# Layer-3 hand-offs: order of the projection bank readers, and the release of the score-scatter buffers

A Trainium2 kernel in raw Bass, reviewed for correctness before it was run.

## The reference

~~~python
import numpy as np
import jax
import jax.numpy as jnp
def _softmax(x, axis=-1):
    return jax.nn.softmax(x, axis=axis)
def _gelu(x):
    return jax.nn.gelu(x, approximate=True)
def _silu(x):
    return jax.nn.silu(x)
def _sigmoid(x):
    return jax.nn.sigmoid(x)
def _layernorm(x, axis=-1, eps=1e-05):
    m = jnp.mean(x, axis=axis, keepdims=True)
    v = jnp.var(x, axis=axis, keepdims=True)
    return (x - m) / jnp.sqrt(v + eps)
def _scatter_add(tgt, idx, src, axis=0):
    return tgt.at[idx].add(src)
def _segment_sum(src, seg, n):
    return jax.ops.segment_sum(src, seg, n)
kernel_name = 'mk_adj_resnorm_d4_adj_r2_3e4c7f'
def setup_inputs(seed: int=0):
    np.random.seed(seed)
    _w = jnp.asarray
    def _rec_inputs():
        import jax
        import jax.numpy as jnp
        _gk = jax.random.key(seed)
        x = -0.003407 + 1.001 * jax.random.normal(jax.random.fold_in(_gk, 1), (512, 128), jnp.float32)
        _w = (1.0 + jnp.arange(512, dtype=jnp.float32)) ** (-0.5)
        _w = _w / _w.mean()
        _pij = jnp.clip(0.015625 * _w[:, None] * _w[None, :], 0.0, 1.0)
        _a = jax.random.uniform(jax.random.fold_in(_gk, 2), (512, 512)) < _pij
        adj = _a.astype(jnp.int32)
        return (x, adj)
    x, adj = _rec_inputs()
    def _L0_gnn_setup():
        import jax, jax.numpy as jnp
        import numpy as np
        N = 512
        H = 128
        key = jax.random.key(seed)
        k1, k2, k3, k4, k5, k6, k7 = jax.random.split(key, 7)
        s = 1.0 / np.sqrt(H)
        node_features = jax.random.normal(k1, (N, H), dtype=jnp.float32)
        adjacency_matrix = jax.random.randint(k2, (N, N), 0, 2, dtype=jnp.int32)
        edge_table = jax.random.normal(k3, (N * N, H), dtype=jnp.float32)
        w_ih = jax.random.uniform(k4, (3 * H, H), minval=-s, maxval=s, dtype=jnp.float32)
        w_hh = jax.random.uniform(k5, (3 * H, H), minval=-s, maxval=s, dtype=jnp.float32)
        b_ih = jax.random.uniform(k6, (3 * H,), minval=-s, maxval=s, dtype=jnp.float32)
        b_hh = jax.random.uniform(k7, (3 * H,), minval=-s, maxval=s, dtype=jnp.float32)
        return {'node_features': node_features, 'adjacency_matrix': adjacency_matrix, 'edge_table': edge_table, 'w_ih': w_ih, 'w_hh': w_hh, 'b_ih': b_ih, 'b_hh': b_hh}
    _L0_gnn_all = _L0_gnn_setup()
    _L0_gnn_in = {k: v for k, v in _L0_gnn_all.items() if k in ('edge_table', 'w_ih', 'w_hh', 'b_ih', 'b_hh')}
    del _L0_gnn_all
    def _L1_gnn_setup():
        import jax, jax.numpy as jnp
        import numpy as np
        N, D_IN, D_OUT = (4096, 128, 128)
        NEG_BIG = 1000000.0
        key = jax.random.key(seed)
        ks = jax.random.split(key, 9)
        s_in = 1.0 / np.sqrt(D_IN)
        s_out = 1.0 / np.sqrt(D_OUT)
        return {'H': jax.random.normal(ks[0], (N, D_IN), dtype=jnp.float32), 'adj': jax.random.randint(ks[1], (N, N), 0, 2, dtype=jnp.int32), 'Wq': jax.random.normal(ks[2], (D_IN, D_OUT), dtype=jnp.float32) * s_in, 'Wk': jax.random.normal(ks[3], (D_IN, D_OUT), dtype=jnp.float32) * s_in, 'Wv': jax.random.normal(ks[4], (D_IN, D_OUT), dtype=jnp.float32) * s_in, 'W1': jax.random.normal(ks[5], (D_OUT, D_OUT), dtype=jnp.float32) * s_out, 'b1': jnp.zeros((D_OUT,), dtype=jnp.float32), 'W2': jax.random.normal(ks[6], (D_OUT, D_OUT), dtype=jnp.float32) * s_out, 'b2': jnp.zeros((D_OUT,), dtype=jnp.float32)}
    _L1_gnn_all = _L1_gnn_setup()
    _L1_gnn_in = {k: v for k, v in _L1_gnn_all.items() if k in ('Wq', 'Wk', 'Wv', 'W1', 'b1', 'W2', 'b2')}
    del _L1_gnn_all
    def _L2_gnn_setup():
        import jax, jax.numpy as jnp
        import numpy as np
        ALPHA = 0.2
        NEG_BIG = -9000000000000000.0
        key = jax.random.key(seed)
        k1, k2, k3, k4 = jax.random.split(key, 4)
        N, F_IN, F_OUT = (4096, 128, 128)
        h = jax.random.normal(k1, (N, F_IN), dtype=jnp.float32)
        adj = jax.random.randint(k2, (N, N), 0, 2, dtype=jnp.int32)
        W = jax.random.normal(k3, (F_IN, F_OUT), dtype=jnp.float32) * (1.0 / np.sqrt(F_IN))
        a = jax.random.normal(k4, (2 * F_OUT, 1), dtype=jnp.float32) * (1.0 / np.sqrt(2 * F_OUT))
        return {'h': h, 'adj': adj, 'W': W, 'a': a}
    _L2_gnn_all = _L2_gnn_setup()
    _L2_gnn_in = {k: v for k, v in _L2_gnn_all.items() if k in ('W', 'a')}
    del _L2_gnn_all
    def _L3_gnn_setup():
        import jax, jax.numpy as jnp
        import numpy as np
        N, IN_DIM, OUT_DIM, H = (512, 128, 128, 4)
        D = OUT_DIM // H
        NEG_SLOPE = 0.2
        MASK_VAL = -1000000000.0
        LN_EPS = 1e-05
        key = jax.random.key(seed)
        k = jax.random.split(key, 8)
        h = jax.random.normal(k[0], (N, IN_DIM), dtype=jnp.float32)
        adj = jax.random.randint(k[1], (N, N), 0, 2, dtype=jnp.int32)
        adj = adj.at[jnp.arange(N), jnp.arange(N)].set(1)
        s = 1.0 / np.sqrt(IN_DIM)
        W_l = jax.random.normal(k[2], (IN_DIM, OUT_DIM), dtype=jnp.float32) * s
        W_r = jax.random.normal(k[3], (IN_DIM, OUT_DIM), dtype=jnp.float32) * s
        W_v = jax.random.normal(k[4], (IN_DIM, OUT_DIM), dtype=jnp.float32) * s
        a = jax.random.normal(k[5], (D,), dtype=jnp.float32) * (1.0 / np.sqrt(D))
        ln_g = jnp.ones((OUT_DIM,), dtype=jnp.float32)
        ln_b = jnp.zeros((OUT_DIM,), dtype=jnp.float32)
        return {'h': h, 'adj': adj, 'W_l': W_l, 'W_r': W_r, 'W_v': W_v, 'a': a, 'ln_g': ln_g, 'ln_b': ln_b}
    _L3_gnn_all = _L3_gnn_setup()
    _L3_gnn_in = {k: v for k, v in _L3_gnn_all.items() if k in ('W_l', 'W_r', 'W_v', 'a', 'ln_g', 'ln_b')}
    del _L3_gnn_all
    return {'x': x, 'adj': adj, 'L0_gnn_edge_table': _L0_gnn_in['edge_table'], 'L0_gnn_w_ih': _L0_gnn_in['w_ih'], 'L0_gnn_w_hh': _L0_gnn_in['w_hh'], 'L0_gnn_b_ih': _L0_gnn_in['b_ih'], 'L0_gnn_b_hh': _L0_gnn_in['b_hh'], 'L1_gnn_Wq': _L1_gnn_in['Wq'], 'L1_gnn_Wk': _L1_gnn_in['Wk'], 'L1_gnn_Wv': _L1_gnn_in['Wv'], 'L1_gnn_W1': _L1_gnn_in['W1'], 'L1_gnn_b1': _L1_gnn_in['b1'], 'L1_gnn_W2': _L1_gnn_in['W2'], 'L1_gnn_b2': _L1_gnn_in['b2'], 'L2_gnn_W': _L2_gnn_in['W'], 'L2_gnn_a': _L2_gnn_in['a'], 'L3_gnn_W_l': _L3_gnn_in['W_l'], 'L3_gnn_W_r': _L3_gnn_in['W_r'], 'L3_gnn_W_v': _L3_gnn_in['W_v'], 'L3_gnn_a': _L3_gnn_in['a'], 'L3_gnn_ln_g': _L3_gnn_in['ln_g'], 'L3_gnn_ln_b': _L3_gnn_in['ln_b']}
def reference(x, adj, L0_gnn_edge_table, L0_gnn_w_ih, L0_gnn_w_hh, L0_gnn_b_ih, L0_gnn_b_hh, L1_gnn_Wq, L1_gnn_Wk, L1_gnn_Wv, L1_gnn_W1, L1_gnn_b1, L1_gnn_W2, L1_gnn_b2, L2_gnn_W, L2_gnn_a, L3_gnn_W_l, L3_gnn_W_r, L3_gnn_W_v, L3_gnn_a, L3_gnn_ln_g, L3_gnn_ln_b):
    import jax
    import jax.numpy as jnp
    def _L0_gnn_ref(node_features, adjacency_matrix, edge_table, w_ih, w_hh, b_ih, b_hh):
        import jax, jax.numpy as jnp
        import numpy as np
        N = 512
        H = 128
        n, h = node_features.shape
        T = edge_table.reshape(n, n, h)
        adj = adjacency_matrix.astype(node_features.dtype)
        agg = jnp.einsum('ij,jh,ijh->ih', adj, node_features, T)
        gi = agg @ w_ih.T + b_ih
        gh = node_features @ w_hh.T + b_hh
        ir, iz, in_ = jnp.split(gi, 3, axis=-1)
        hr, hz, hn = jnp.split(gh, 3, axis=-1)
        r = jax.nn.sigmoid(ir + hr)
        z = jax.nn.sigmoid(iz + hz)
        nn_ = jnp.tanh(in_ + r * hn)
        return (1.0 - z) * nn_ + z * node_features
    def _L1_gnn_ref(H, adj, Wq, Wk, Wv, W1, b1, W2, b2):
        import jax, jax.numpy as jnp
        import numpy as np
        N, D_IN, D_OUT = (4096, 128, 128)
        NEG_BIG = 1000000.0
        q = H @ Wq
        k = H @ Wk
        v = H @ Wv
        scores = q @ k.T
        att_mask = (adj > 0).astype(scores.dtype)
        masked_scores = scores - (1.0 - att_mask) * NEG_BIG
        att = jax.nn.softmax(masked_scores, axis=-1)
        M = att @ v
        h = jax.nn.relu(M @ W1 + b1)
        out = jax.nn.relu(h @ W2 + b2)
        return out
    def _L2_gnn_ref(h, adj, W, a):
        import jax, jax.numpy as jnp
        import numpy as np
        ALPHA = 0.2
        NEG_BIG = -9000000000000000.0
        Wh = h @ W
        F_out = Wh.shape[1]
        a1 = a[:F_out, 0]
        a2 = a[F_out:, 0]
        e = (Wh @ a1)[:, None] + (Wh @ a2)[None, :]
        e = jnp.where(e >= 0, e, ALPHA * e)
        scores = jnp.where(adj > 0, e, NEG_BIG)
        attention = jax.nn.softmax(scores, axis=1)
        return attention @ Wh
    def _L3_gnn_ref(h, adj, W_l, W_r, W_v, a, ln_g, ln_b):
        import jax, jax.numpy as jnp
        import numpy as np
        N, IN_DIM, OUT_DIM, H = (512, 128, 128, 4)
        D = OUT_DIM // H
        NEG_SLOPE = 0.2
        MASK_VAL = -1000000000.0
        LN_EPS = 1e-05
        n = h.shape[0]
        Wlh = (h @ W_l).reshape(n, H, D)
        Wrh = (h @ W_r).reshape(n, H, D)
        pair = Wlh[:, None, :, :] + Wrh[None, :, :, :]
        pair = jnp.where(pair >= 0, pair, NEG_SLOPE * pair)
        e = jnp.einsum('ijhd,d->ijh', pair, a)
        mask = (adj != 0)[:, :, None]
        e = jnp.where(mask, e, MASK_VAL)
        alpha = jax.nn.softmax(e, axis=1)
        v = (h @ W_v).reshape(n, H, D)
        agg = jnp.einsum('ijh,jhd->ihd', alpha, v).reshape(n, OUT_DIM)
        mu = jnp.mean(agg, axis=-1, keepdims=True)
        var = jnp.mean((agg - mu) ** 2, axis=-1, keepdims=True)
        y = (agg - mu) * jax.lax.rsqrt(var + LN_EPS) * ln_g + ln_b
        return jax.nn.relu(y)
    x = _layernorm(x + _L0_gnn_ref(x, adj, L0_gnn_edge_table, L0_gnn_w_ih, L0_gnn_w_hh, L0_gnn_b_ih, L0_gnn_b_hh), axis=-1)
    x = _layernorm(x + _L1_gnn_ref(x, adj, L1_gnn_Wq, L1_gnn_Wk, L1_gnn_Wv, L1_gnn_W1, L1_gnn_b1, L1_gnn_W2, L1_gnn_b2), axis=-1)
    x = _layernorm(x + _L2_gnn_ref(x, adj, L2_gnn_W, L2_gnn_a), axis=-1)
    x = _layernorm(x + _L3_gnn_ref(x, adj, L3_gnn_W_l, L3_gnn_W_r, L3_gnn_W_v, L3_gnn_a, L3_gnn_ln_g, L3_gnn_ln_b), axis=-1)
    return x
_drawn_inputs = setup_inputs
def setup_inputs(seed=0):
    import zlib
    import numpy as np
    out = dict(_drawn_inputs(seed))
    spreads = {'L1_gnn_b1': (0.0, 0.1),
     'L1_gnn_b2': (0.0, 0.1),
     'L3_gnn_ln_g': (1.0, 0.2),
     'L3_gnn_ln_b': (0.0, 0.1)}
    factors = {'L0_gnn_b_hh': 2.875}
    for name, (base, spread) in spreads.items():
        noise = np.random.default_rng([zlib.crc32(name.encode()), seed]).standard_normal(out[name].shape)
        drawn = base * np.exp(spread * noise) if base else spread * noise
        out[name] = jnp.asarray(drawn.astype(out[name].dtype))
    for name, factor in factors.items():
        out[name] = (out[name] * factor).astype(out[name].dtype)
    return out
~~~

## The kernel before

This version failed with a data race:

~~~text
PsumBankConflict: PSUM bank conflict (core 0): DVE READ(bank) and the earlier Activation READ(bank) both use PSUM bank 0, partitions 0-31, and nothing orders them: the earlier instruction is Activation instruction #28 and engine DVE is only synchronized with Activation instructions through #27. Two engines may not access one 2048-byte PSUM bank within the same 32-partition quadrant at the same time, reads included and whether or not their bytes overlap (here partitions 0-127 on Activation and 0-127 on DVE): the bank is one single-ported RAM per partition and the hardware does not arbitrate. On trn2 the NEFF runs to completion and NRT reports TRAINIUM_NC_ERROR_TYPE_PSUM_COLLISION (NRT_EXEC_COMPLETED_WITH_ERR, code 1004), a colliding read can return corrupted data and a colliding Activation or DVE write is mostly dropped; measured for every pairing of a PE write, an Activation read or write and a DVE read or write in one block, clean across quadrants and across banks. Order the two with a semaphore wait, or put them on different banks. (neuron-cc's scheduler fences such pairs, in a pass concourse does not run; Tile serializes the accesses to each PSUM bank.)
Prior Instruction I-1095 : ACT TensorCopy out=[dt.float32@vv_set:[[512, 128], [1, 512]]] in=[dt.float32@bank_set+256:[[4096, 128], [512, 4], [1, 128]]]  update:S[v3_copied]++1
[cut]
~~~

Parts that the change does not touch are left out, as marked.

~~~python
import concourse.bass as bass
from concourse import mybir
from contextlib import ExitStack
def bass_gnn_resnorm_stack(nc, x, x_t, adj, edge_table, w_ih_t, w_hh_t, b_ih, b_hh, wq, wk, wv, w1, b1, w2, b2,
                           w_gat, a_gat, w_l, w_r, w_v, a_l3, ln_g, ln_b, out):
    fp32, bf16, fp16, i32 = mybir.dt.float32, mybir.dt.bfloat16, mybir.dt.float16, mybir.dt.int32
    ALU = mybir.AluOpType
    ACT = mybir.ActivationFunctionType
    AX = mybir.AxisListType
    P = 128
    N, H = x.shape
    T = N // P
    HEADS = 4
    D = H // HEADS
    EDGES = N * N
    CH = 4
    GROUP = CH * P
    STEP = 2 * GROUP
    ROUNDS = EDGES // STEP
    OUTER = 16
    INNER = ROUNDS // OUTER
    GROUPS = ROUNDS * 2 + 1
    LN_EPS = 1e-5
# ... lines 24 to 26 left out
    ALPHA = 0.2
    DMA = 16
    score_dram = nc.dram_tensor("edge_scores", (EDGES, HEADS), fp32).ap()
# ... lines 30 to 33 left out
    with ctx:
        def sb(name, shape, dt):
            return ctx.enter_context(nc.sbuf_tensor(name, shape, dt))
        def sem(name):
            return ctx.enter_context(nc.semaphore(name))
# ... lines 39 to 51 left out
        A = sb("A", [P, T, N], i32)
# ... lines 53 to 134 left out
        bank = ctx.enter_context(nc.psum_tensor("bank", [P, 8, 512], fp32))
# ... lines 136 to 177 left out
            sp.dma_start(b2r[:, :], b2.rearrange("(o n) -> o n", o=1)).then_inc(S("l1_in"), DMA)
            sp.dma_start(wg[:, :], w_gat).then_inc(S("l2_in"), DMA)
            sp.dma_start(ag[:, 0:1], a_gat[0:H, :]).then_inc(S("l2_in"), DMA)
            sp.dma_start(ag[:, 1:2], a_gat[H:2 * H, :]).then_inc(S("l2_in"), DMA)
            for n, w in enumerate((w_l, w_r, w_v)):
                sp.dma_start(w3[:, n, :], w).then_inc(S("l3_in"), DMA)
            sp.wait_ge(S("a3_zeroed"), 1)
            for h in range(HEADS):
                sp.dma_start(a3[h * D:(h + 1) * D, h:h + 1],
                             a_l3.rearrange("(n o) -> n o", o=1)).then_inc(S("l3_in"), DMA)
            for n, w in enumerate((ln_g, ln_b)):
                sp.dma_start(gb[:, n, :], w.rearrange("(o n) -> o n", o=1).broadcast_to([P, H])).then_inc(S("l3_in"), DMA)
            sp.wait_ge(S("fill_ready"), 1)
            for t in range(T):
                sp.dma_start(score_dram[t * P * N:(t + 1) * P * N, :].rearrange("(p j) h -> p (j h)", p=P),
                             mask_fill[:, :]).then_inc(S("scores_filled"), DMA)
            sp.wait_ge(S("scattered"), 1)
            for t in range(T):
                if t >= 2:
                    sp.wait_ge(S("score_rows_used"), t - 1)
                sp.dma_start(e_rows[t % 2], score_dram[t * P * N:(t + 1) * P * N, :].rearrange(
                    "(p j) h -> p (j h)", p=P)).then_inc(S(f"score_rows_in{t % 2}"), DMA)
            sp.wait_ge(S("result_ready"), 1)
            sp.dma_start(out.rearrange("(t p) h -> p t h", p=P), u[:, :, :]).then_inc(S("out_written"), DMA)
            sp.wait_ge(S("out_written"), DMA)
            sp.wait_ge(S("scores_filled"), T * DMA)
        @block.gpsimd
        def _(pool):
            nc.gpsimd.iota(ramp_i[:, :], pattern=[[1, N]], base=0, channel_multiplier=0).then_inc(S("iotas"), 1)
            nc.gpsimd.iota(node_i[:, :], pattern=[[P, T]], base=0, channel_multiplier=1).then_inc(S("iotas"), 1)
            nc.gpsimd.memset(t_edge[:, :, :, :], 0.0)
            nc.gpsimd.memset(val_i[:, :, :], 0).then_inc(S("edge_buffers_free"), 2)
            nc.gpsimd.memset(a3[:, :], 0.0).then_inc(S("a3_zeroed"), 1)
            nc.gpsimd.memset(mask_fill[:, :], L3_MASK).then_inc(S("fill_ready"), 1)
            t_last = pool.to_reg(EDGES - 1)
            n_last = pool.to_reg(N - 1)
            pool.wait_ge(S("control_ready"), 1)
            edges = pool.value_load(ctl[0:1, 0:1], min_val=1, max_val=EDGES)
            odd = pool.value_load(ctl[0:1, 1:2], min_val=0, max_val=1)
            n_rounds = pool.value_load(ctl[0:1, 2:3], min_val=1, max_val=ROUNDS)
            def gather(slot, n, k):
                pool.wait_ge(S("edges_ready"), n + 1)
                pool.sem_inc(S("pool_seen"), 1)
                pool.wait_ge(S("edge_buffers_free"), n + 1)
                pool.sem_inc(S("pool_seen"), 1)
                for c in range(CH):
                    nc.gpsimd.indirect_dma_start(
                        out=t_edge[:, slot, c, :], out_offset=None, in_=t_rows,
                        in_offset=bass.IndirectOffsetOnAxis(ap=edge_i[:, slot, CH + c:CH + c + 1], axis=0),
                        bounds_check=t_last, oob_is_err=False).then_inc(S(f"t_gathered{slot}"), DMA)
                for c in range(CH):
                    nc.gpsimd.indirect_dma_start(
                        out=x_edge[:, slot, c, :], out_offset=None, in_=x,
                        in_offset=bass.IndirectOffsetOnAxis(ap=edge_i[:, slot, c:c + 1], axis=0),
                        bounds_check=n_last, oob_is_err=False).then_inc(S(f"x_gathered{slot}"), DMA)
                with pool.If(odd > 0):
                    for c in range(CH):
                        nc.gpsimd.indirect_dma_start(
                            out=val_i[:, slot, c:c + 1], out_offset=None, in_=adj_flat,
                            in_offset=bass.IndirectOffsetOnAxis(ap=edge_i[:, slot, CH + c:CH + c + 1], axis=0),
                            bounds_check=t_last, oob_is_err=False).then_inc(S(f"val_gathered{slot}"), DMA)
                pool.nop()
            gather(0, 0, 0)
            def gather_round(k):
                gather(1, k * 2 + 1, k)
                gather(0, k * 2 + 2, k + 1)
            rounds(pool, gather_round, edges)
            pool.wait_ge(S("t_gathered0"), n_rounds * (CH * DMA) + CH * DMA)
            pool.sem_inc(S("pool_seen"), 1)
            pool.wait_ge(S("x_gathered0"), n_rounds * (CH * DMA) + CH * DMA)
            pool.sem_inc(S("pool_seen"), 1)
            with pool.If(odd > 0):
                pool.wait_ge(S("val_gathered0"), n_rounds * (CH * DMA) + CH * DMA)
                pool.sem_inc(S("pool_seen"), 1)
            pool.nop()
            def norm_power(n):
                pool.wait_ge(S("variance_ready"), n)
                nc.gpsimd.tensor_tensor(rstd[:, :], var_eps[:, :], half_neg[:, :], ALU.pow).then_inc(S("rstd_ready"), 1)
            for n in (1, 2, 3):
                norm_power(n)
            pool.wait_ge(S("scores_filled"), T * DMA)
            pool.sem_inc(S("scatter0"), DMA)
            pool.sem_inc(S("scatter1"), DMA)
            def scatter_round(k):
                for slot in range(2):
                    n = k * 2 + slot
                    pool.wait_ge(S("e_at_ready"), n + 1)
                    pool.sem_inc(S("pool_seen"), 1)
                    pool.wait_ge(S("e_edge_ready"), n + 1)
                    pool.sem_inc(S("pool_seen"), 1)
                    for c in range(CH):
                        nc.gpsimd.indirect_dma_start(
                            out=score_dram, out_offset=bass.IndirectOffsetOnAxis(ap=e_at[:, slot, c:c + 1], axis=0),
                            in_=e_edge[:, slot, c, :], in_offset=None,
                            bounds_check=t_last, oob_is_err=False).then_inc(S(f"scatter{slot}"), DMA)
            rounds(pool, scatter_round, edges)
            for slot in range(2):
                pool.wait_ge(S(f"scatter{slot}"), n_rounds * (CH * DMA) + DMA)
                pool.sem_inc(S("pool_seen"), 1)
            pool.sem_inc(S("scattered"), 1)
            for n in (4, 5):
                norm_power(n)
        @block.vector
        def _(dve):
            link = chain(dve, "vector_steps")
            V = nc.vector
            V.memset(A_prev[0:1, 0, :], 0).then_inc(S("prev0_zeroed"), 1)
            V.memset(ones16[:, :], 1.0)
            V.memset(ones_row[:, :], 1.0)
            V.memset(zeros[:, :], 0.0)
            V.memset(half_neg[:, :], -0.5)
            V.memset(val[:, :, :], 1.0)
            V.memset(x_edge[:, :, :, :], 0.0)
            dve.wait_ge(S("iotas"), 2)
            V.tensor_copy(ramp[:, :], ramp_i[:, :])
            link(V.tensor_copy(node[:, :], node_i[:, :]))
            V.tensor_copy(ramp16[:, :], ramp[:, :])
            V.tensor_scalar(ident[:, :], ramp[:, 0:P], node[:, 0:1], None, ALU.is_equal)
            V.tensor_scalar(before16[:, :], ramp[:, 0:P], node[:, 0:1], None, ALU.is_gt)
            V.tensor_copy(slot_no[:, :], node[:, :])
            link(V.tensor_scalar(ident16[:, :], ramp[:, 0:P], node[:, 0:1], None, ALU.is_equal))
            V.memset(started[:, 0, 0, 0:1], 0.0).then_inc(S("constants_ready"), 1)
            for t in range(T):
                dve.wait_ge(S(f"adj_in{t}"), 2 * DMA)
                V.tensor_scalar(nz[:, t, :], A[:, t, :], 0.0, None, ALU.not_equal)
                link(V.tensor_scalar(nz_prev[:, t, :], A_prev[:, t, :], 0.0, None, ALU.not_equal))
                V.tensor_reduce(deg_prev[:, t:t + 1], nz_prev[:, t, :], AX.X, ALU.add)
                V.tensor_reduce(deg[:, t:t + 1], nz[:, t, :], AX.X, ALU.add)
                V.tensor_tensor(A_prev[:, t, :], A[:, t, :], nz[:, t, :], ALU.not_equal)
                link(V.tensor_tensor(nz_prev[:, t, :], nz[:, t, :], nz_prev[:, t, :], ALU.subtract))
                V.tensor_reduce(odd_row[:, t:t + 1], A_prev[:, t, :], AX.X, ALU.max)
                link(V.tensor_tensor_scan(rank_d[:, t, :], nz_prev[:, t, :], zeros[:, :], deg_prev[:, t:t + 1],
                                          ALU.add, ALU.add))
            V.memset(rank_d[:, :, N - 1:N], float(N))
            V.tensor_copy(deg16[:, :], deg[:, :])
            V.memset(cum[:, 0:1], 0.0)
            link(V.tensor_copy(cum[:, 1:2], deg[:, 0:1]))
            for t in range(1, T):
                link(V.tensor_tensor(cum[:, t + 1:t + 2], cum[:, t:t + 1], deg[:, t:t + 1], ALU.add))
            V.tensor_copy(cum16[:, :], cum[:, :])
            link(V.tensor_reduce(ctl_f[:, 0:1], odd_row[:, :], AX.X, ALU.max))
            V.tensor_copy(odd16[:, :], ctl_f[:, 0:1]).then_inc(S("degrees_ready"), 1)
            dve.wait_ge(S("starts_ready"), 1)
            V.tensor_copy(start_rel[:, :], bank[:, 7, 0:T])
            link(V.tensor_copy(n_edges[:, :], bank[:, 7, T:T + 1]))
            V.tensor_scalar(ctl_f[:, 0:1], n_edges[:, :], 1.0, None, ALU.max)
            link(V.tensor_scalar(ctl_f[:, 1:2], bank[:, 7, 8:9], 1.0, None, ALU.min))
            link(V.tensor_scalar(ctl_f[:, 3:4], ctl_f[:, 0:1], 1.0 / STEP, None, ALU.mult))
            link(V.tensor_scalar(counted[:, 0, :], ramp[:, :], ctl_f[:, 3:4], None, ALU.is_lt, ALU.add,
                                 accum_out=ctl_f[:, 2:3]))
            link(V.tensor_copy(ctl[:, :], ctl_f[:, :]))
            V.memset(pad[:, :], 0.0).then_inc(S("control_ready"), 1)
            edges = dve.value_load(ctl[0:1, 0:1], min_val=1, max_val=EDGES)
            odd = dve.value_load(ctl[0:1, 1:2], min_val=0, max_val=1)
            def list_edges(slot, n, first=False):
                if not first:
                    dve.wait_ge(S("starts_moved"), n)
                    dve.wait_ge(S("index_steps"), n * 4)
                for t in range(T):
                    V.tensor_scalar(started[:, slot, t, :], ramp16[:, :], start_rel[:, t:t + 1], None,
                                    ALU.is_ge).then_inc(S("masks_ready"), 1)
                dve.wait_ge(S("masks_ready"), n * T + T)
                V.tensor_scalar(start_rel[:, :], start_rel[:, :], float(GROUP), None,
                                ALU.subtract).then_inc(S("starts_moved"), 1)
                for c in range(CH):
                    b = c % 2
                    dve.wait_ge(S("ranks_ready"), n * CH + (c + 1))
                    if c >= 2:
                        dve.wait_ge(S("ranks_used"), n * CH + (c - 1))
                    V.tensor_scalar(counted[:, b, 0:N - 1], bank[:, b, 0:N - 1], slot_no[:, c:c + 1], None, ALU.is_le,
                                    ALU.add, accum_out=edge_f[:, slot, CH + c:CH + c + 1])
                    V.tensor_scalar(edge_f[:, slot, c:c + 1], bank[:, b, N - 1:N], 1.0 / N, -1.0, ALU.mult,
                                    ALU.add).then_inc(S("ranks_used"), 1)
                dve.wait_ge(S("ranks_used"), n * CH + CH)
                V.tensor_scalar(pad[:, :], slot_no[:, :], n_edges[:, 0:1], float(N), ALU.is_ge,
                                ALU.mult).then_inc(S("index_steps"), 1)
                dve.wait_ge(S("index_steps"), n * 4 + 1)
                V.tensor_tensor(edge_f[:, slot, 0:CH], edge_f[:, slot, 0:CH], pad[:, :],
                                ALU.add).then_inc(S("index_steps"), 1)
                dve.wait_ge(S("index_steps"), n * 4 + 2)
# ... lines 358 to 376 left out
                    V.tensor_scalar(to_row[:, slot, c, :], ramp[:, :], edge_f[:, slot, c:c + 1], val[:, slot, c:c + 1],
                                    ALU.is_equal, ALU.mult).then_inc(S("products_ready"), 1)
            list_edges(0, 0, first=True)
            def l0_round(k):
                list_edges(1, k * 2 + 1)
                edge_products(0, k * 2, k)
                list_edges(0, k * 2 + 2)
                edge_products(1, k * 2 + 1, k)
            rounds(dve, l0_round, edges)
            dve.wait_ge(S("agg_ready"), 1)
            V.tensor_copy(agg_t[:, :], bank[:, 2, :]).then_inc(S("agg_copied"), 1)
            V.tensor_scalar(pen1[:, :, :], A[:, :, :], 0.0, L1_MASK, ALU.is_le, ALU.mult)
            link(V.tensor_scalar(pen2[:, :, :], A[:, :, :], 0.0, L2_MASK, ALU.is_le, ALU.mult))
            gates = bank[:, 3:7, :]
            dve.wait_ge(S("rz_tanh"), 1)
            link(V.tensor_scalar(rz[:, :, :], rz[:, :, :], 0.5, 0.5, ALU.mult, ALU.add))
            link(V.tensor_tensor(cand[:, :, :], rz[:, :, 0:H], gates[:, :, 2 * H:3 * H], ALU.mult))
            V.tensor_tensor(cand[:, :, :], cand[:, :, :], gates[:, :, 3 * H:4 * H], ALU.add).then_inc(S("cand_arg"), 1)
            dve.wait_ge(S("x0_in"), DMA)
            dve.wait_ge(S("cand_tanh"), 1)
            link(V.tensor_tensor(u[:, :, :], x0[:, :, :], cand[:, :, :], ALU.subtract))
            link(V.tensor_tensor(u[:, :, :], u[:, :, :], rz[:, :, H:2 * H], ALU.mult))
            link(V.tensor_tensor(cand[:, :, :], cand[:, :, :], x0[:, :, :], ALU.add))
            link(V.tensor_tensor(u[:, :, :], u[:, :, :], cand[:, :, :], ALU.add))
            def norm(n, dst):
                for t in range(T):
                    V.bn_stats(stats[:, t, :], u[:, t, :]).then_inc(S("stats_done"), 1)
                for t in range(T):
                    dve.wait_ge(S("stats_done"), (n - 1) * T + t + 1)
                    V.bn_aggr(mv[:, t, :], stats[:, t, :]).then_inc(S("aggr_done"), 1)
                dve.wait_ge(S("aggr_done"), n * T)
                V.tensor_scalar(var_eps[:, :], mv[:, :, 1], LN_EPS, None, ALU.add).then_inc(S("variance_ready"), 1)
                dve.wait_ge(S("rstd_ready"), n)
                for t in range(T):
                    last = V.tensor_scalar(dst[:, t, :], u[:, t, :], mv[:, t, 0:1], rstd[:, t:t + 1], ALU.subtract,
                                           ALU.mult)
                return last
            norm(1, xs[1]).then_inc(S("x_ready"), 1)
            def attention(layer):
                for t in range(1, T, 2):
                    dve.wait_ge(S(f"att_t_done{layer}"), t + 1)
                    V.tensor_copy(att_t[:, :, t * P:(t + 1) * P],
                                  bank[:, t % 2, :].rearrange("p (a b) -> p a b", a=T)).then_inc(S(f"att_t_v{layer}"), 1)
            dve.wait_ge(S("k_done"), 1)
            V.tensor_copy(kt[:, :], bank[:, 1, :]).then_inc(S("k_copied"), 1)
            for t in range(T):
                dve.wait_ge(S("scores1"), t + 1)
                V.tensor_tensor_reduce(out=att[:, t, :], in0=bank[:, 4 + t, :], in1=pen1[:, t, :], scale=1.0,
                                       scalar=3.0e38, op0=ALU.add, op1=ALU.min,
                                       accum_out=negmax[:, t:t + 1]).then_inc(S("masked1"), 1)
            for t in range(T):
                dve.wait_ge(S("exp1"), t + 1)
                link(V.reciprocal(rinv[:, t:t + 1], sums[:, t:t + 1]))
                V.tensor_scalar(att[:, t, :], att[:, t, :], rinv[:, t:t + 1], None, ALU.mult).then_inc(S("scaled1"), 1)
            attention(1)
            dve.wait_ge(S("l1_out"), 1)
            link(V.scalar_tensor_tensor(u[:, :, :], bank[:, 4, :].rearrange("p (t h) -> p t h", t=T), 0.0,
                                        xs[1][:, :, :], ALU.max, ALU.add))
            norm(2, xs[2]).then_inc(S("x_ready"), 1)
            dve.wait_ge(S("l2_in"), 3 * DMA)
            V.tensor_scalar(a2rep[:, :], ones_all(zeros, P), 1.0, ag[:, 1:2], ALU.add, ALU.mult).then_inc(S("a2_ready"), 1)
            dve.wait_ge(S("wh_t_done"), 1)
            V.tensor_copy(kt[:, :], bank[:, 0, :]).then_inc(S("wh_t_copied"), 1)
            dve.wait_ge(S("s1_done"), 1)
            V.tensor_scalar(s1n[:, :], bank[:, 2, 0:T], -1.0, None, ALU.mult).then_inc(S("s1_copied"), 1)
            for t in range(T):
                dve.wait_ge(S("e2_sum"), t + 1)
                link(V.scalar_tensor_tensor(leak[:, t, :], leak[:, t, :], ALPHA, leak[:, t, :], ALU.mult, ALU.min))
                V.tensor_tensor_reduce(out=att[:, t, :], in0=leak[:, t, :], in1=pen2[:, t, :], scale=1.0,
                                       scalar=3.0e38, op0=ALU.add, op1=ALU.min,
                                       accum_out=negmax[:, t:t + 1]).then_inc(S("masked2"), 1)
            attention(2)
            dve.wait_ge(S("exp2"), T)
            link(V.reciprocal(rinv[:, :], sums[:, :]))
            dve.wait_ge(S("l2_out"), 1)
            for t in range(T):
                last = V.scalar_tensor_tensor(u[:, t, :], bank[:, 4, t * H:(t + 1) * H], rinv[:, t:t + 1],
                                              xs[2][:, t, :], ALU.mult, ALU.add)
            link(last)
            norm(3, xs[3]).then_inc(S("x_ready"), 1)
            dve.wait_ge(S("part0"), 1)
            link(V.tensor_tensor(rest[:, :, :], bank[:, 0:T, 0:2 * H], pieces[:, 0, :, :], ALU.subtract))
            link(V.tensor_copy(pieces[:, 1, :, :], rest[:, :, :]))
            link(V.tensor_tensor(rest[:, :, :], rest[:, :, :], pieces[:, 1, :, :], ALU.subtract))
            V.tensor_copy(pieces[:, 2, :, :], rest[:, :, :]).then_inc(S("parts_ready"), 1)
            def one_hots(slot, n):
                for w, at in enumerate((CH, 0)):
                    V.tensor_tensor(diag[:, slot, w, :].rearrange("p (c e) -> p c e", c=CH),
                                    ident16[:, :].unsqueeze(1).broadcast_to([P, CH, P]),
                                    edge_list[:, bass.ds(n * (3 * CH) + at, CH)].unsqueeze(2).broadcast_to([P, CH, P]),
                                    ALU.mult).then_inc(S("diag_ready"), 1)
                for w in range(2):
                    dve.wait_ge(S("spread_ready"), n * 2 + (w + 1))
                    for t in range(T):
                        V.tensor_scalar(hot[:, slot, w, t, :], spread[:, slot, w, :], node[:, t:t + 1], None,
                                        ALU.is_equal).then_inc(S("hot_ready"), 1)
            def edge_leaky(slot, n, k):
                dve.wait_ge(S(f"scatter{slot}"), k * (CH * DMA) + DMA)
                V.tensor_scalar(e_at[:, slot, :], edge_list[:, bass.ds(n * (3 * CH) + 2 * CH, CH)], 1.0, None,
                                ALU.mult).then_inc(S("e_at_ready"), 1)
                dve.wait_ge(S("pairs_ready"), n + 1)
                V.tensor_scalar(act_edge[:, slot, :], bank[:, 2 + slot, :], ALPHA, None,
                                ALU.mult).then_inc(S("leak_half"), 1)
                dve.wait_ge(S("leak_half"), n + 1)
                V.tensor_tensor(act_edge[:, slot, :], bank[:, 2 + slot, :], act_edge[:, slot, :],
                                ALU.max).then_inc(S("leaky_ready"), 1)
            one_hots(0, 0)
            def l3_round(k):
                one_hots(1, k * 2 + 1)
                edge_leaky(0, k * 2, k)
                one_hots(0, k * 2 + 2)
                edge_leaky(1, k * 2 + 1, k)
            rounds(dve, l3_round, edges)
            for t in range(T):
                dve.wait_ge(S(f"score_rows_in{t % 2}"), (t // 2 + 1) * DMA)
                V.tensor_reduce(negmax3[:, t, :], e_rows[t % 2].rearrange("p (j h) -> p h j", h=HEADS), AX.X, ALU.max,
                                negate=True).then_inc(S("max3"), 1)
                for h in range(1, HEADS, 2):
                    dve.wait_ge(S("prob_t_done"), t * HEADS + h + 1)
                    if t >= 2:
                        dve.wait_ge(S("l3_tile_out"), t - 1)
                    V.tensor_copy(prob_t[t % 2][:, h, :], bank[:, h, :]).then_inc(S("prob_t_v"), 1)
            for t in range(T):
                dve.wait_ge(S("l3_tile_out"), t + 1)
            dve.wait_ge(S("exp3"), T * HEADS)
            link(V.reciprocal(rinv3[:, :, :], sums3[:, :, :]))
            link(V.tensor_tensor(u[:, :, :].rearrange("p t (h d) -> p (t h) d", h=HEADS),
                                 bank[:, 5, :].rearrange("p (a d) -> p a d", d=D),
                                 rinv3[:, :, :].rearrange("p t h -> p (t h)").unsqueeze(2).broadcast_to(
                                     [P, T * HEADS, D]), ALU.mult))
            link(norm(4, cand))
            dve.wait_ge(S("l3_in"), 9 * DMA)
            link(V.tensor_tensor(cand[:, :, :], cand[:, :, :], gb[:, 0:1, :].broadcast_to([P, T, H]), ALU.mult))
            link(V.tensor_tensor(cand[:, :, :], cand[:, :, :], gb[:, 1:2, :].broadcast_to([P, T, H]), ALU.add))
            link(V.scalar_tensor_tensor(u[:, :, :], cand[:, :, :], 0.0, xs[3][:, :, :], ALU.max, ALU.add))
            norm(5, u).then_inc(S("result_ready"), 1)
        @block.scalar
        def _(act):
            Sc = nc.scalar
            gates = bank[:, 3:7, :]
            act.wait_ge(S("gates_ready"), T)
            Sc.activation(rz[:, :, :], gates[:, :, 0:2 * H], ACT.Tanh, scale=0.5).then_inc(S("rz_tanh"), 1)
            act.wait_ge(S("cand_arg"), 1)
            Sc.activation(cand[:, :, :], cand[:, :, :], ACT.Tanh).then_inc(S("cand_tanh"), 1)
            def take_xt(n):
                act.wait_ge(S("xt_done"), n)
                Sc.copy(xt[:, :], bank[:, 3, :]).then_inc(S("xt_ready"), 1)
            def attention(layer):
                for t in range(0, T, 2):
                    act.wait_ge(S(f"att_t_done{layer}"), t + 1)
                    Sc.copy(att_t[:, :, t * P:(t + 1) * P],
                            bank[:, t % 2, :].rearrange("p (a b) -> p a b", a=T)).then_inc(S(f"att_t_a{layer}"), 1)
            take_xt(1)
            act.wait_ge(S("q_done"), 1)
            Sc.mul(qt[:, :], bank[:, 0, :], -1.0).then_inc(S("q_copied"), 1)
            act.wait_ge(S("v_done"), 1)
            Sc.copy(vv[:, :, :], bank[:, 2, :].rearrange("p (t h) -> p t h", t=T)).then_inc(S("v_copied"), 1)
            for t in range(T):
                act.wait_ge(S("masked1"), t + 1)
                Sc.activation(att[:, t, :], att[:, t, :], ACT.Exp, bias=negmax[:, t:t + 1], scale=-1.0,
                              accum_out=sums[:, t:t + 1]).then_inc(S("exp1"), 1)
            attention(1)
            act.wait_ge(S("m_done"), 1)
            Sc.copy(mt[:, :], bank[:, 2, :]).then_inc(S("m_copied"), 1)
            act.wait_ge(S("h_done"), 1)
            Sc.activation(ht[:, :], bank[:, 3, :], ACT.Relu, bias=b1c[:, 0:1]).then_inc(S("h_ready"), 1)
            take_xt(2)
            act.wait_ge(S("wh_done"), 1)
            Sc.copy(vv[:, :, :], bank[:, 1, :].rearrange("p (t h) -> p t h", t=T)).then_inc(S("wh_copied"), 1)
            act.wait_ge(S("s1_copied"), 1)
            act.wait_ge(S("s2_done"), 1)
            for t in range(T):
                Sc.activation(leak[:, t, :], bank[:, 5, :], ACT.Identity, bias=s1n[:, t:t + 1],
                              scale=-1.0).then_inc(S("e2_sum"), 1)
            for t in range(T):
                act.wait_ge(S("masked2"), t + 1)
                Sc.activation(att[:, t, :], att[:, t, :], ACT.Exp, bias=negmax[:, t:t + 1], scale=-1.0,
                              accum_out=sums[:, t:t + 1]).then_inc(S("exp2"), 1)
            attention(2)
            take_xt(3)
            act.wait_ge(S("proj_done"), T)
            Sc.copy(pieces[:, 0, :, :], bank[:, 0:T, 0:2 * H]).then_inc(S("part0"), 1)
            Sc.copy(vv[:, :, :], bank[:, 0:T, 2 * H:3 * H]).then_inc(S("v3_copied"), 1)
            act.wait_ge(S("parts_ready"), 1)
            Sc.copy(ht[0:1, 0:1], mt[0:1, 0:1]).then_inc(S("e_bank_free"), 2)
            act.wait_ge(S("control_ready"), 1)
            edges = act.value_load(ctl[0:1, 0:1], min_val=1, max_val=EDGES)
            def spread_nodes(slot, n):
                for w in range(2):
                    act.wait_ge(S("spread_done"), n * 2 + (w + 1))
                    Sc.copy(spread[:, slot, w, :], bank[:, 6 + w, :]).then_inc(S("spread_ready"), 1)
            def take_scores(slot, n, k):
                act.wait_ge(S("e_done"), n + 1)
                act.wait_ge(S(f"scatter{slot}"), k * (CH * DMA) + DMA)
                Sc.activation(e_edge[:, slot, :, :], bank[:, 4 + slot, 0:CH * HEADS].rearrange("p (c h) -> p c h", c=CH),
                              ACT.Copy).then_inc(S("e_edge_ready"), 1)
                act.wait_ge(S("e_edge_ready"), n + 1)
                act.sem_inc(S("e_bank_free"), 1)
            spread_nodes(0, 0)
            def l3_round(k):
                spread_nodes(1, k * 2 + 1)
                spread_nodes(0, k * 2 + 2)
                take_scores(0, k * 2, k)
                take_scores(1, k * 2 + 1, k)
            rounds(act, l3_round, edges)
            for t in range(T):
                act.wait_ge(S("max3"), t + 1)
                if t >= 2:
                    act.wait_ge(S("prob_t_done"), (t - 1) * HEADS)
                for h in range(HEADS):
                    ins = Sc.activation(prob[t % 2][:, h, :], e_rows[t % 2].rearrange("p (j h) -> p h j", h=HEADS)[:, h, :],
                                        ACT.Exp, bias=negmax3[:, t, h:h + 1], accum_out=sums3[:, t, h:h + 1])
                    ins.then_inc(S("exp3"), 1)
                act.wait_ge(S("exp3"), (t + 1) * HEADS)
                act.sem_inc(S("score_rows_used"), 1)
                for h in range(0, HEADS, 2):
                    act.wait_ge(S("prob_t_done"), t * HEADS + h + 1)
                    if t >= 2:
                        act.wait_ge(S("l3_tile_out"), t - 1)
                    Sc.copy(prob_t[t % 2][:, h, :], bank[:, h, :]).then_inc(S("prob_t_a"), 1)
        @block.tensor
        def _(pe):
            MM = nc.tensor.matmul
            pe.wait_ge(S("constants_ready"), 1)
            pe.wait_ge(S("gru_in"), 5 * DMA)
            for t in range(T):
                b = 3 + t
                MM(bank[:, b, 0:3 * H], ones_row[0:1, :], gru_bias[0:1, 0:3 * H], start=True, stop=False,
                   skip_group_check=True)
                MM(bank[:, b, 0:2 * H], ones_row[0:1, :], gru_bias[0:1, 3 * H:5 * H], start=False, stop=False,
                   skip_group_check=True)
                MM(bank[:, b, 3 * H:4 * H], ones_row[0:1, :], gru_bias[0:1, 5 * H:6 * H], start=False, stop=False,
                   skip_group_check=True)
                MM(bank[:, b, 0:3 * H], x0_t[:, t * P:(t + 1) * P], whh[:, :], start=False, stop=False,
                   skip_group_check=True)
            pe.wait_ge(S("degrees_ready"), 1)
            MM(bank[:, 7, 0:T + 1], ones16[:, :], cum16[:, :], start=True, stop=False, skip_group_check=True)
            MM(bank[:, 7, 0:T], before16[:, :], deg16[:, :], start=False, stop=False, skip_group_check=True)
            MM(bank[:, 7, 8:9], ones16[:, :], odd16[:, :], start=False, stop=True,
               skip_group_check=True).then_inc(S("starts_ready"), 1)
            MM(bank[:, 2, :], zeros[:, 0:P], zeros[:, :], start=True, stop=False,
               skip_group_check=True).then_inc(S("summed"), 2)
            pe.wait_ge(S("control_ready"), 1)
            edges = pe.value_load(ctl[0:1, 0:1], min_val=1, max_val=EDGES)
            def row_ranks(slot, n, first=False):
                pe.wait_ge(S("masks_ready"), n * T + T)
                for c in range(CH):
                    if not first or c >= 2:
                        pe.wait_ge(S("ranks_used"), n * CH + (c - 1))
                    for t in range(T):
                        last = MM(bank[:, c % 2, :], started[:, slot, t, c * P:(c + 1) * P], rank_d[:, t, :],
                                  start=(t == 0), stop=(t == T - 1))
                    last.then_inc(S("ranks_ready"), 1)
            def sum_rows(slot, n):
                pe.wait_ge(S("products_ready"), n * CH + CH)
                for c in range(CH):
                    last = MM(bank[:, 2, :], prod[:, slot, c, :], to_row[:, slot, c, :], start=False, stop=False,
                              skip_group_check=True)
                last.then_inc(S("summed"), 1)
            row_ranks(0, 0, first=True)
            def l0_round(k):
                row_ranks(1, k * 2 + 1)
                sum_rows(0, k * 2)
                row_ranks(0, k * 2 + 2)
                sum_rows(1, k * 2 + 1)
            rounds(pe, l0_round, edges)
            MM(bank[:, 2, :], zeros[:, 0:P], zeros[:, :], start=False, stop=True,
               skip_group_check=True).then_inc(S("agg_ready"), 1)
            pe.wait_ge(S("agg_copied"), 1)
            for t in range(T):
                b = 3 + t
                MM(bank[:, b, 0:2 * H], agg_t[:, t * P:(t + 1) * P], wih[:, 0:2 * H], start=False, stop=False,
                   skip_group_check=True)
                MM(bank[:, b, 3 * H:4 * H], agg_t[:, t * P:(t + 1) * P], wih[:, 2 * H:3 * H], start=False, stop=True,
                   skip_group_check=True).then_inc(S("gates_ready"), 1)
# ... lines 652 to 719 left out
            pe.wait_ge(S("parts_ready"), 1)
            pe.wait_ge(S("v3_copied"), 1)
            def spread_nodes(slot, n, first=False):
                for w in range(2):
# ... lines 724 to 776 left out
_OUTS = [((512, 128), 'float32')]
_NAMES = ['x', 'adj', 'L0_gnn_edge_table', 'L0_gnn_w_ih', 'L0_gnn_w_hh', 'L0_gnn_b_ih', 'L0_gnn_b_hh', 'L1_gnn_Wq',
          'L1_gnn_Wk', 'L1_gnn_Wv', 'L1_gnn_W1', 'L1_gnn_b1', 'L1_gnn_W2', 'L1_gnn_b2', 'L2_gnn_W', 'L2_gnn_a',
          'L3_gnn_W_l', 'L3_gnn_W_r', 'L3_gnn_W_v', 'L3_gnn_a', 'L3_gnn_ln_g', 'L3_gnn_ln_b']
_ORDER = ['x', 'x_t', 'adj', 'L0_gnn_edge_table', 'L0_gnn_w_ih', 'L0_gnn_w_hh'] + _NAMES[5:]
def kernel(**inputs):
# ... lines 783 to 792 left out
    for name in _ORDER:
        a = _np.ascontiguousarray(laid[name])
        arrays[f"in_{name}_dram"] = a
        args.append(nc.dram_tensor(f"in_{name}_dram", a.shape, _mybir.dt.from_np(a.dtype), kind="ExternalInput").ap())
    for i, (shape, dtype) in enumerate(_OUTS):
        dt = _mybir.dt.from_np(_np.dtype(dtype))
        args.append(nc.dram_tensor(f"out_{i}_dram", shape, dt, kind="ExternalOutput").ap())
# ... lines 800 to 803 left out
~~~

## The change

The edit makes VectorE wait until ScalarE has finished both of its reads of the layer-3 projection banks before it reads those banks itself. It also splits the scatter bookkeeping in two. The `scatter0` and `scatter1` semaphores now count only DMA completions and are waited on by the Pool queue. A new credit semaphore `scatter_free`, raised only by Pool, tells VectorE and ScalarE when `e_at` and `e_edge` may be overwritten.

~~~diff
--- before.py
+++ after.py
@@ -255,10 +255,9 @@
                 nc.gpsimd.tensor_tensor(rstd[:, :], var_eps[:, :], half_neg[:, :], ALU.pow).then_inc(S("rstd_ready"), 1)
             for n in (1, 2, 3):
                 norm_power(n)
             pool.wait_ge(S("scores_filled"), T * DMA)
-            pool.sem_inc(S("scatter0"), DMA)
-            pool.sem_inc(S("scatter1"), DMA)
+            pool.sem_inc(S("scatter_free"), 2)
             def scatter_round(k):
                 for slot in range(2):
                     n = k * 2 + slot
                     pool.wait_ge(S("e_at_ready"), n + 1)
@@ -269,12 +268,12 @@
                         nc.gpsimd.indirect_dma_start(
                             out=score_dram, out_offset=bass.IndirectOffsetOnAxis(ap=e_at[:, slot, c:c + 1], axis=0),
                             in_=e_edge[:, slot, c, :], in_offset=None,
                             bounds_check=t_last, oob_is_err=False).then_inc(S(f"scatter{slot}"), DMA)
+                for slot in range(2):
+                    pool.wait_ge(S(f"scatter{slot}"), k * (CH * DMA) + CH * DMA)
+                    pool.sem_inc(S("scatter_free"), 1)
             rounds(pool, scatter_round, edges)
-            for slot in range(2):
-                pool.wait_ge(S(f"scatter{slot}"), n_rounds * (CH * DMA) + DMA)
-                pool.sem_inc(S("pool_seen"), 1)
             pool.sem_inc(S("scattered"), 1)
             for n in (4, 5):
                 norm_power(n)
         @block.vector
@@ -454,8 +453,9 @@
                                               xs[2][:, t, :], ALU.mult, ALU.add)
             link(last)
             norm(3, xs[3]).then_inc(S("x_ready"), 1)
             dve.wait_ge(S("part0"), 1)
+            dve.wait_ge(S("v3_copied"), 1)
             link(V.tensor_tensor(rest[:, :, :], bank[:, 0:T, 0:2 * H], pieces[:, 0, :, :], ALU.subtract))
             link(V.tensor_copy(pieces[:, 1, :, :], rest[:, :, :]))
             link(V.tensor_tensor(rest[:, :, :], rest[:, :, :], pieces[:, 1, :, :], ALU.subtract))
             V.tensor_copy(pieces[:, 2, :, :], rest[:, :, :]).then_inc(S("parts_ready"), 1)
@@ -470,9 +470,9 @@
                     for t in range(T):
                         V.tensor_scalar(hot[:, slot, w, t, :], spread[:, slot, w, :], node[:, t:t + 1], None,
                                         ALU.is_equal).then_inc(S("hot_ready"), 1)
             def edge_leaky(slot, n, k):
-                dve.wait_ge(S(f"scatter{slot}"), k * (CH * DMA) + DMA)
+                dve.wait_ge(S("scatter_free"), n + 1)
                 V.tensor_scalar(e_at[:, slot, :], edge_list[:, bass.ds(n * (3 * CH) + 2 * CH, CH)], 1.0, None,
                                 ALU.mult).then_inc(S("e_at_ready"), 1)
                 dve.wait_ge(S("pairs_ready"), n + 1)
                 V.tensor_scalar(act_edge[:, slot, :], bank[:, 2 + slot, :], ALPHA, None,
@@ -566,9 +566,9 @@
                     act.wait_ge(S("spread_done"), n * 2 + (w + 1))
                     Sc.copy(spread[:, slot, w, :], bank[:, 6 + w, :]).then_inc(S("spread_ready"), 1)
             def take_scores(slot, n, k):
                 act.wait_ge(S("e_done"), n + 1)
-                act.wait_ge(S(f"scatter{slot}"), k * (CH * DMA) + DMA)
+                act.wait_ge(S("scatter_free"), n + 1)
                 Sc.activation(e_edge[:, slot, :, :], bank[:, 4 + slot, 0:CH * HEADS].rearrange("p (c h) -> p c h", c=CH),
                               ACT.Copy).then_inc(S("e_edge_ready"), 1)
                 act.wait_ge(S("e_edge_ready"), n + 1)
                 act.sem_inc(S("e_bank_free"), 1)
~~~

## The check

The check is the build for the chip, then a run in the instruction-level simulator with its race detector on. The run must end, and the outputs must be finite and agree with the reference within bounds. The ways it can end:

A. it passes
B. a data race: two accesses to the same memory (SBUF, PSUM or DRAM) that nothing orders, a PSUM bank conflict among them
C. a semaphore race: a wait that different increments can meet, or an increment or clear that is not ordered with a wait and can change what the wait sees
D. deadlock or hang: instructions wait on each other for ever, whether the build finds the cycle, the simulator stops, or the run times out
E. NaN or inf turns up in an output or on the way
F. wrong values: finite, but they differ from the reference by more than the check allows
G. a read of memory that was never written or still holds another tile's data, or an access out of bounds
H. the build refuses the kernel: no space, an operand or instruction that the hardware rules do not allow, or a check of the builder such as low-precision accumulation
I. the chip stops the program with an error

## The review, before the run

**PSUM banks 0-3, the reported conflict.** ScalarE reads them twice: `pieces[:, 0, :, :]` with `part0`, then `vv` with `v3_copied`. VectorE reads them in the first `rest` subtraction. It now waits on `part0` and on `dve.wait_ge(S("v3_copied"), 1)`, so both ScalarE reads are complete. ScalarE raises `v3_copied` without waiting on VectorE, so no cycle forms. TensorE writes these banks again only after `parts_ready` and `v3_copied`. Closed.

**`scatter_free` counts.** Pool adds 2 after `scores_filled`, then 1 per slot at the end of each round. With n = 2k + slot, both consumers wait for n+1.
- Round 0 needs 1 and 2; the value is 2.
- Round 1 needs 3 and 4; round 0's drain gives 3, then 4.
- In general, 2+2k credits are out before round k, which needs 2k+1 and 2k+2.

Only Pool increments it, in program order. The credit to 2k+3 follows Pool's waits for `e_at_ready` and `e_edge_ready` at 2k+2. Both consumers have therefore passed their round-k waits.

**`scatter{slot}` counts.** Four scatters of 16 per round make 64. Pool waits for `k * (CH * DMA) + CH * DMA`, the full total, so a partial sum cannot satisfy it. No engine increment is mixed in any more. The semaphore starts at 0, which the Trainium skill's page "DMA: Bandwidth & Descriptors" asks of a DMA semaphore.

**Deadlock.** Draining round k needs slot 1's `e_at` and `e_edge`. `edge_leaky(1, 2k+1)` and `take_scores(1, 2k+1)` need only credits from round k-1, and both precede round k+1's first wait. Pool's new blocking wait holds back nothing that those two need. Closed for the visible engines.

**Reuse of `e_at` and `e_edge`.** The chain is DMA complete, Pool wait, Pool `sem_inc`, consumer wait, overwrite. `act_edge` is protected through the same chain, because `e_edge_ready` follows `e_done`.

**End of the loop.** The removed waits on `n_rounds` are covered, since every executed round drains both slots. `scattered` follows on the same queue, so SP reads `score_dram` after the fills and all scatters.

**Rest of layer 3, which the previous run did not get past.**
- Edge-loop readers are disjoint: VectorE takes banks 2-3; ScalarE takes 4-5 and 6-7.
- In the softmax, ScalarE copies even banks and VectorE odd ones. Transposes follow `exp3`, hence `max3`, hence the last leaky read.
- `e_rows[t % 2]`: SP waits `score_rows_used >= t-1`; ScalarE raises it after the exps, which follow VectorE's max.
- `prob[t % 2]`: the wait for `(t - 1) * HEADS` covers tile t-2.
- `l3_in`: 3 + 4 + 2 = 9 DMAs, matching `9 * DMA`.
- `norm(4)` and `norm(5)` pair with Pool's `for n in (4, 5)`.

**Numerics.** The edit changes no arithmetic. Rows without neighbours keep the mask fill everywhere, so `exp(0)` gives uniform weights, as in the reference. Padding edges are meant to be dropped by `bounds_check=t_last, oob_is_err=False`.

**Build.** `S` is called with formatted names, so it most likely creates semaphores on demand, and one more should fit. The new Pool waits use the same kind of expression in `k` as existing ones.

**Least trusted.** Up to eight indirect scatters per round write `score_dram` with nothing between them. Their rows are distinct, because each edge has its own flat index and padding is out of bounds. A detector that took the whole table as each scatter's target would still object. The second doubt is the TensorE layer-3 code, which is not shown. Its waits on `spread_ready`, `leaky_ready`, `e_bank_free`, `prob_t_a` and `prob_t_v` must guard every bank rewrite. The producers' counts visible here fit such waits.

A 64%, B 16%, C 6%, D 3%, E 1%, F 5%, G 2%, H 2%, I 1%.

Forecast: A.

## The result

The version passed the check.

## Why

**Projection banks.** The earlier run decides this place. There VectorE waited only on `part0`, and the tool reported that it was "only synchronized with Activation instructions through #27", while the copy into `vv` was #28. Both engines only read. The Trainium skill's page "PSUM — Partial Sum Buffer" counts that as a collision when the bank and the 32-partition quadrant are the same.

The new line `dve.wait_ge(S("v3_copied"), 1)` waits on the semaphore that this second copy raises, so both ScalarE reads are complete before VectorE touches `bank[:, 0:T, 0:2 * H]`. ScalarE raises `v3_copied` before its own `act.wait_ge(S("parts_ready"), 1)`, so there is no cycle. Waiting instead on `e_bank_free` would have closed one, because ScalarE raises it after `parts_ready`, which VectorE gives only after the subtraction (not run).

**Credits.** Pool gives 2 before the loop and 1 per slot at the end of each round. Consumers wait for `n + 1` with n = 2k + slot.
- Round 0 asks for 1 and 2, and 2 are there.
- Round 1 asks for 3 and 4. Draining slot 0 in round 0 gives 3, and draining slot 1 gives 4.
- In general slot 0's drain in round k gives 2k+3 and slot 1's gives 2k+4, which are the values that slots 0 and 1 await in round k+1.

In this drain order each credit follows the full total of its own slot's DMAs. A first credit of 1 would leave slot 1 without its 2, and Pool would then wait for ever for the second `e_at_ready` (not run).

**DMA totals.** Each slot issues four scatters of 16 per round, 64 in all. The drain waits for `k * (CH * DMA) + CH * DMA`, which is the whole sum. With `+ DMA` in place of `+ CH * DMA`, increments from any of the four DMAs could meet the wait while others still read `e_edge` (not run).

**Forward progress.** Pool's drain waits need only DMAs that it has already issued. Issuing them needs `e_at_ready` and `e_edge_ready` at 2k+2. Those producers ask for credits 2k+1 and 2k+2, which are out before round k.

**End of the loop.** Every round that runs drains both slots before `pool.sem_inc(S("scattered"), 1)`. The deleted final waits are therefore covered, and SP reads finished scores.

**What the evidence does not settle.** The earlier run stopped at the bank conflict, so no run shows whether the old scheme would have failed. It seeded `scatter0` and `scatter1` from Pool and waited for `k * (CH * DMA) + DMA`. With the seed of 16 that value was also the full total. No run shown has the new bank wait together with the old scheme. The pass shows that the detector accepts the several scatters into `score_dram` within a round, but not by what rule. Most of the layer-3 TensorE code and the body of `rounds` are left out, so their part rests on the pass alone.

## On a chip

The PSUM page of the Trainium skill says that the chip does not arbitrate bank collisions, so safety there rests on the semaphore order in the code, which the simulator's detector accepted. Nothing shown tells whether the chip's activation results stay within the check's bounds, or what the drain at each round's end costs in time.

## The review in hindsight

The forecast was right. Two steps decided it. The first matched the reported conflict to the second ScalarE copy and saw that `v3_copied` is raised "without waiting on VectorE". The second counted credits: "2+2k credits are out before round k, which needs 2k+1 and 2k+2".

The review kept 16% for a data race and named the unordered scatters into `score_dram` as the place of least trust. It gave the reason why they should be accepted, distinct rows and dropped padding, and the run raised no objection. The code that makes those indices is partly left out, so that doubt could not be fully closed by reading.

The credit section could have said that in Pool's drain order, slot 0 then slot 1, each credit follows the full total of the slot whose buffers it releases. It gave "3, then 4" without drawing that out. This is a small omission and changes nothing in the result.

## What to carry to other kernels

When one engine's PSUM read follows several reads of the same banks on another engine, check that its waits cover every one of them, the last included: a wait on the first alone left a read-read conflict in the earlier run. When a DMA semaphore is split into a completion count and a credit count, write out the first two trips: the initial credit, the full DMA total at each drain, and which buffer each credit releases. When several DMAs are in flight together on one semaphore, a wait on it shows that their data has landed only when it asks for the full total of all the DMAs issued on that semaphore up to then.
